# A change to a kernel

A Trainium2 kernel in raw Bass. Each change is traced through the code before it is run; then its result is given, and at the end why.

## The inputs

From the reference program:

~~~python
kernel_name = 'mk_conv_attn_hybrid_d4_conv_nhwc1024_r4_fd8e2f'
~~~

The reference program's inputs, by name, type and shape:

~~~text
x: float32 [8, 16, 16, 256]
L0_conv_w_qkv0: float32 [256, 768]
L0_conv_w_out0: float32 [256, 256]
L0_conv_w_qkv1: float32 [256, 768]
L0_conv_w_out1: float32 [256, 256]
L1_conv_qkv_w: float32 [256, 768]
L1_conv_qkv_b: float32 [768]
L1_conv_proj_w: float32 [256, 256]
L1_conv_proj_b: float32 [256]
L1_conv_rel_pos_h: float32 [111, 16]
L1_conv_rel_pos_w: float32 [55, 16]
L2_attn_wq: float32 [256, 256]
L2_attn_bq: float32 [256]
L2_attn_wk: float32 [256, 256]
L2_attn_bk: float32 [256]
L2_attn_wv: float32 [256, 256]
L2_attn_bv: float32 [256]
L2_attn_wo: float32 [256, 256]
L2_attn_bo: float32 [256]
L2_attn_gamma: float32 [256]
L2_attn_beta: float32 [256]
L2_ffn_Wg: float32 [8, 256]
L2_ffn_gate_bank: float32 [8, 256, 256]
L2_ffn_up_bank: float32 [8, 256, 256]
L2_ffn_down_bank: float32 [8, 256, 256]
L3_attn_w_attn: float32 [256, 768]
L3_attn_b_attn: float32 [768]
L3_attn_w_proj: float32 [256, 256]
L3_attn_b_proj: float32 [256]
L3_ffn_Wg: float32 [8, 256]
L3_ffn_routing_bias: float32 [8]
L3_ffn_W1: float32 [8, 682, 256]
L3_ffn_W2: float32 [8, 682, 256]
L3_ffn_W3: float32 [8, 256, 682]
L3_ffn_Ws1: float32 [682, 256]
L3_ffn_Ws2: float32 [682, 256]
L3_ffn_Ws3: float32 [256, 682]
~~~

## The kernel

This version passes the check below. Parts that the changes do not touch are left out, as marked.

~~~python
from contextlib import ExitStack
import concourse.bass as bass
import numpy as np
from concourse import mybir
F32, R32, BF16 = mybir.dt.float32, mybir.dt.float32r, mybir.dt.bfloat16
ALU = mybir.AluOpType
ACT = mybir.ActivationFunctionType
AX = mybir.AxisListType
P = 128
IMAGES, SIDE, D = 8, 16, 256
SEQ = SIDE * SIDE
TOKENS = IMAGES * SEQ
TILES = TOKENS // P
KD = D // P
HEADS, DH = 16, 16
BLOCK = 512
BLOCKS = TOKENS // BLOCK
# ... lines 18 to 22 left out
class Phase:
    def __init__(self, nc, name):
        self.nc, self.name, self.ctx, self.sems = nc, name, ExitStack(), []
    def sem(self, name):
        s = self.ctx.enter_context(self.nc.semaphore(f"{self.name}_{name}"))
        self.sems.append(s)
        return s
    def sbuf(self, name, shape, dt=F32):
        return self.ctx.enter_context(self.nc.sbuf_tensor(f"{self.name}_{name}", shape, dt))
    def __enter__(self):
        return self
    def __exit__(self, *e):
        if e[0] is None:
# ... lines 36 to 41 left out
class Chain:
    def __init__(self, eng, sem):
        self.eng, self.sem, self.n = eng, sem, 0
    def __call__(self, ins):
# ... lines 46 to 55 stand in the diff
    link(dve.tensor_tensor(t, r, r, ALU.mult))
    link(dve.tensor_tensor(t, t, ve, ALU.mult))
    link(dve.tensor_scalar(t, t, -0.5, 1.5, ALU.mult, ALU.add))
    link(dve.tensor_tensor(r, r, t, ALU.mult))
def normalise(nc, G, name, norm, loads=(), splits=(), stats_there=False, eps=1e-5):
    X, U, RT, ident, ps = G["X"], G["U"], G["RT"], G["ident"], G["psum"]
    gn = norm == "group"
    with Phase(nc, name) as ph:
# ... lines 64 to 71 left out
        transposed, evacuated, stats = ph.sem("transposed"), ph.sem("evacuated"), ph.sem("stats")
        group_in, group_out, var_ready, std_ready = (ph.sem("group_in"), ph.sem("group_out"),
                                                     ph.sem("var_ready"), ph.sem("std_ready"))
        chain, normed = ph.sem("chain"), ph.sem("normed")
        w_loaded, w_hi, w_lo = ph.sem("w_loaded"), ph.sem("w_hi"), ph.sem("w_lo")
        src = X if gn else U
        mean = (lambda t: ME[:, 0, t:t + 1]) if gn else (lambda t: MV[:, t, 0:1])
        def pair(b):
            return ps[:, b % 4, :].rearrange("p (k t) -> p k t", k=KD)
        with nc.Block() as block:
            @block.sync
            def _(sp):
                with nc.allow_non_contiguous_dma("512 biases, one to a partition"):
                    for dst, src in loads:
                        sp.dma_start(dst, src).then_inc(w_loaded, 16)
                if loads:
                    sp.wait_ge(w_loaded, 16 * len(loads))
            @block.gpsimd
            def _(pool):
                for i, (raw, halves) in enumerate(splits):
                    pool.wait_ge(w_hi, i + 1)
                    pool.tensor_tensor(halves[:, 1], raw[:], halves[:, 0], ALU.subtract).then_inc(w_lo, 1)
# ... lines 94 to 110 left out
            def _(act):
                def evacuate():
                    for b in range(IMAGES):
                        act.wait_ge(transposed, b + 1)
                        act.activation(RT[:, :, b * SEQ:(b + 1) * SEQ], pair(b), ACT.Copy).then_inc(evacuated, 1)
                def split_weights():
                    if splits:
                        act.wait_ge(w_loaded, 16 * len(loads))
                    for raw, halves in splits:
                        act.activation(halves[:, 0], raw[:], ACT.Copy).then_inc(w_hi, 1)
# ... lines 121 to 130 left out
            def _(dve):
                link = Chain(dve, chain)
                for t in range(0 if stats_there else TILES):
                    if gn:
                        b, k = t // KD, t % KD
                        dve.wait_ge(evacuated, b + 1)
                        dve.bn_stats(ST[:, t, :], RT[:, k, b * SEQ:(b + 1) * SEQ]).then_inc(stats, 1)
                    else:
                        dve.bn_stats(ST[:, t, :], X[:, t, :]).then_inc(stats, 1)
                made = 0 if stats_there else TILES
                for t in range(TILES):
                    if not stats_there:
# ... lines 143 to 145 left out
                if gn:
# ... lines 147 to 152 left out
                    link(dve.tensor_tensor(VE[:], ME[:, 1, :], TM[:], ALU.subtract))
# ... lines 154 to 158 left out
                for t in range(TILES):
                    if gn:
                        b, k = t // KD, t % KD
                        dst = RT[:, k, b * SEQ:(b + 1) * SEQ]
                        dve.tensor_scalar(dst, dst, mean(t), RS[:, t:t + 1], ALU.subtract, ALU.mult)\
                           .then_inc(normed, 1)
                    else:
                        dve.tensor_scalar(U[:, t, :], X[:, t, :], mean(t), RS[:, t:t + 1],
                                          ALU.subtract, ALU.mult).then_inc(normed, 1)
def project(nc, G, name, jobs, scr_v=None):
    RT, QF, KF, ps = G["RT"], G["QF"], G["KF"], G["psum"]
# ... lines 170 to 179 stand in the diff
        spilled = [ph.sem(f"spilled{u}") for u in range(4)]
# ... lines 181 to 193 stand in the diff
        def v_tiles(n, h):
            _, _, vt, _, _, block = part_of(n)
            return vt[:, 4 * block + 2 * h:4 * block + 2 * h + 2, :]
        with nc.Block() as block:
            @block.sync
            def _(sp):
                for n in range(STEPS):
                    _, _, vt, scr_q, scr_k, block = part_of(n)
                    tokens = slice(block * BLOCK, (block + 1) * BLOCK)
                    for u in range(4):
                        sp.wait_ge(part3, 4 * n + u + 1)
                        dst = (scr_q, scr_k)[u // 2][:, (u % 2) * P:(u % 2 + 1) * P, tokens]
                        sp.dma_start(dst.rearrange("a p n -> p a n"), PT[:, u, :, :]).then_inc(spilled[u], 16)
                    if scr_v is not None:
                        sp.wait_ge(v_ready, 2 * n + 2)
                        dst = scr_v[tokens, :].rearrange("(t p) n -> p t n", p=P)
                        sp.dma_start(dst, vt[:, 4 * block:4 * block + 4, :]).then_inc(v_spilled, 16)
                if scr_v is not None:
                    sp.wait_ge(v_spilled, 16 * STEPS)
                for u in range(4):
                    sp.wait_ge(spilled[u], 16 * STEPS)
# ... lines 215 to 236 stand in the diff
            @block.scalar
            def _(act):
                for n in range(STEPS):
# ... lines 240 to 245 stand in the diff
                            act.activation(feat(u, n), ps[:, u, :], ACT.Copy).then_inc(f_ready, 1)
                    if not bias:
                        for h in range(2):
                            act.wait_ge(v_done, 2 * n + h + 1)
# ... lines 250 to 271 stand in the diff
                        dve.wait_ge(part2, 4 * n + u + 1)
                        dve.tensor_tensor(PT[:, u, 2, :], R1[:, u, :], PT[:, u, 1, :], ALU.subtract).then_inc(part3, 1)
                    if bias:
                        for h in range(2):
                            dve.wait_ge(v_done, 2 * n + h + 1)
                            dve.tensor_tensor(v_tiles(n, h), v_bank(h), part_of(n)[0]["bias_v"][:],
# ... lines 278 to 298 stand in the diff
    K = STACK + SHIFT if softmax else STACK
    RING = 3
    PR = 8
# ... lines 302 to 304 left out
    AT_TURN, AT_DIVIDE, AT_NORMED, AT_SPLIT, AT_OUT = (5, 7, 9, 11, (13, 14)) if softmax else (5, 6, 9, 10, (13, 13))
    TURNS = UNITS // PER_BANK
    with Phase(nc, name) as ph:
        QS = ph.sbuf("q_stack", [P, RING, HEADS, SEQ], BF16)
        KS = ph.sbuf("k_stack", [P, RING, HEADS, SEQ], BF16)
        RL = ph.sbuf("rel_stack", [P, RING, HEADS, SEQ], BF16) if rel else None
        VS = ph.sbuf("v_image", [P, 2, UNITS, 32])
        QK = ph.sbuf("staged", [STACK, 2, HEADS, SEQ], BF16) if rows else None
        VG = ph.sbuf("v_rows", [P, 2, 2, UNITS, DH]) if rows else None
# ... lines 314 to 329 stand in the diff
        per_half = 16 * 2
        def st_bank(u):
            if softmax:
# ... lines 333 to 338 left out
        def index(b, n, k=0):
            return b * n + k
        def load_stack(eng, b, which, with_rel):
            for i, pair in enumerate(PAIRS):
                r = slice(i * DH, (i + 1) * DH)
                for j in which:
                    src = (scr_q, scr_k)[j][pair[j], :, bass.ds(b * SEQ, SEQ)].rearrange("(h c) t -> c h t", c=DH)
                    dst = QK[r, j, :, :] if rows else (QS, KS)[j][r, b % RING, :, :]
                    eng.dma_start(dst, src).then_inc(S["stacked"], 16)
            if with_rel:
                for i in range(6):
                    src = scr_r[i, :, bass.ds(b * SEQ, SEQ)].rearrange("(h c) t -> c h t", c=DH)
                    eng.dma_start(RL[i * DH:(i + 1) * DH, b % RING, :, :], src).then_inc(S["stacked"], 16)
        with nc.Block() as block:
            @block.sync
            def _(sp):
                def hold(sem, value):
                    sp.wait_ge(sem, value)
                    sp.sem_inc(S["sp_steps"], 1)
                def load_v(b):
                    if not (isinstance(b, int) and b == 0):
                        hold(S["v_loaded"], b * 256)
                    for h in range(HEADS):
                        src = scr_v[bass.ds(b * SEQ, SEQ), h * DH:(h + 1) * DH].rearrange("(g s) d -> s g d", s=DH)
                        sp.dma_start(VG[(h % 8) * DH:(h % 8 + 1) * DH, b % 2, h // 8, :, :], src).then_inc(S["v_loaded"], 16)
                def stack(b):
                    hold(S["stacked"], index(b, 16 * n_stack))
# ... lines 366 to 368 left out
                def place_max(b, half):
# ... lines 370 to 372 left out
                    for part in range(2):
                        row = QS[STACK + part:STACK + part + 1, b % RING, half * 8:half * 8 + 8, :]
                        sp.dma_start(row, MR[:, half, part, :]).then_inc(S["max_placed"], 16)
# ... lines 376 to 387 left out
                sp.dma_start(WR[:], wo.rearrange("(k p) n -> p k n", p=P)).then_inc(S["w_loaded"], 16)
                if bo is not None:
                    sp.dma_start(BO[:], bo.partition_broadcast(P)).then_inc(S["w_loaded"], 16)
# ... lines 391 to 408 left out
            def _(pe):
                def stack_there(b):
                    if rows:
                        pe.wait_ge(S["permuted"], index(b, 2, 2))
                    else:
                        pe.wait_ge(S["stacked"], index(b, 16 * n_stack, 16 * n_stack))
                def scores_for_max(b, slot, u):
                    pe.wait_ge(S["s_used"], index(b, UNITS, u + 1))
# ... lines 417 to 422 left out
                    last.then_inc(S["s_done"], 1)
                def turn_max(b, half):
                    pe.wait_ge(S["s_used"], index(b, UNITS, 8 * half + 8 + 2))
                    pe.wait_ge(S["max_ready"], index(b, 2, half))
# ... lines 427 to 429 left out
                    last.then_inc(S["max_turned"], 1)
                def scores(b, slot, u):
                    if u % PER_BANK == 0:
                        pe.wait_ge(S["probs"], index(b, TURNS, u // PER_BANK + 1))
                    if softmax and u % 8 == 0:
                        pe.wait_ge(S["max_placed"], index(b, 2 * per_half, (u // 8 + 1) * per_half))
                    for t in range(2):
                        if softmax:
                            last = pe.matmul(st_bank(u)[:, t, :], cols(KS, K, slot, u, t, P), cols(QS, K, slot, u, 0, SEQ),
                                             start=True, stop=not rel)
                            if rel:
                                last = pe.matmul(st_bank(u)[:, t, :], G["where"][0:STACK, t * P:(t + 1) * P],
                                                 cols(RL, STACK, slot, u, 0, SEQ), start=False, stop=True)
# ... lines 443 to 447 left out
                def values(b, quad, k):
                    if not rows and k % 2 == 0 or not softmax and k != 3:
                        return
                    if k == (0 if rows else 1 if softmax else 3):
                        if quad % 2 == 0:
                            pe.wait_ge(S["cr_ready"], index(b, 2, quad // 2 + 1))
                        pe.wait_ge(S["v_copied"], index(b, 4, quad + 1))
                    n = k + 1 if rows else 4
                    pe.wait_ge(S["probs"], index(b, TURNS, (4 * quad + n) // PER_BANK + ST_BANKS))
                    bank = ps[:, 4, :]
                    for t in (k // 2,) if softmax and not rows else range(2):
                        for j in range(4):
                            u = 4 * quad + (k if rows else j)
                            col = slice(32 * j, 32 * j + 32)
                            if rows:
                                pv = PB[:, u % PR, t, :].rearrange("p (a j s) -> p j a s", j=4, s=DH)[:, j]
                                out = bank[col, (u % 8) * 64:(u % 8) * 64 + 64]
                                last = pe.matmul(out, VS[:, t, u, :], pv, start=t == 0, stop=t == 1)
                            elif softmax:
                                out = bank[col, (quad % 2) * SEQ:(quad % 2 + 1) * SEQ]
                                last = pe.matmul(out, VS[:, t, u, :], PB[:, u % PR, t, :], start=t == 0, stop=t == 1)
                            else:
                                out = bank[col, (quad % 2) * SEQ + t * P:(quad % 2) * SEQ + (t + 1) * P]
                                last = pe.matmul(out, VS[:, t, u, :], PB[:, u % PR, t, 0:P], start=True, stop=True)
                    if k == 3:
                        last.then_inc(S["pv_done"], 1)
# ... lines 474 to 480 stand in the diff
                        last = pe.transpose(ps[:, 5 + t, a * P:(a + 1) * P], CR[:, a, t * P:(t + 1) * P], ident[:])
                    last.then_inc(S["c_turned"], 1)
                def turn_normed(b):
                    pe.wait_ge(S["cn_ready"], index(b, 2, 2))
                    out = ps[:, 5, :].rearrange("p (k t) -> p k t", k=KD)
                    for t in range(2):
                        for k in range(KD):
                            last = pe.transpose(out[:, k, t * P:(t + 1) * P], CN[:, t, k * P:(k + 1) * P], ident[:])
# ... lines 489 to 499 stand in the diff
                    for u in range(UNITS):
                        if softmax and ahead:
                            if u == 0:
# ... lines 503 to 509 left out
                        elif not first:
# ... lines 511 to 515 left out
                        if not first and u in (AT_TURN, AT_TURN + 1):
                            turn_context(i - 1, u - AT_TURN)
                        if not first and u == AT_NORMED:
                            turn_normed(i - 1)
                        for t in range(2):
                            if not first and u == AT_OUT[t]:
                                project_out(i - 1, t)
                stack_there(0)
                if softmax:
                    for u in range(UNITS):
                        scores_for_max(0, 0, u)
                        if u == 9:
# ... lines 528 to 534 stand in the diff
                last = IMAGES - 1
                step(last, last % RING, ahead=False)
                for k in range(4):
                    values(last, 3, k)
                turn_context(last, 0)
                turn_context(last, 1)
                turn_normed(last)
                for t in range(2):
                    project_out(last, t)
            @block.scalar
# ... lines 545 to 550 stand in the diff
                        act.wait_ge(S["c_turned"], index(b, 2, 1))
                    bank = ps[:, 4, :]
                    if rows:
                        src = bank.rearrange("p (g a s) -> p a g s", a=4, s=DH)
                        dst = CR[:, :, half * P:(half + 1) * P].rearrange("p a (g s) -> p a g s", s=DH)
                        act.activation(dst, src, ACT.Copy).then_inc(S["cr_ready"], 1)
                    elif by_columns:
                        for a in range(2):
                            src = bank[:, a * SEQ:(a + 1) * SEQ].rearrange("p (x y) -> p x y", y=SIDE)
                            dst = CR[:, 2 * half + a, :].rearrange("p (y x) -> p x y", x=SIDE)
                            last = act.activation(dst, src, ACT.Copy)
                        last.then_inc(S["cr_ready"], 1)
                    else:
                        act.activation(CR[:, 2 * half:2 * half + 2, :], bank.rearrange("p (a q) -> p a q", a=2),
                                       ACT.Copy).then_inc(S["cr_ready"], 1)
# ... lines 566 to 572 stand in the diff
                            copy_context(i - 1, 1)
                        if u == 12:
                            copy_context(i, 0)
                        if not first and u == AT_SPLIT + 1:
                            split_context(i - 1)
                        if softmax:
                            act.wait_ge(S["st_done"], index(i, UNITS, u + 1))
                            if not (first and u < PR) and u % 4 == 0:
                                act.wait_ge(S["pv_done"], index(i, 4, u // 4 - 1))
                            act.activation(PB[:, u % PR], st_bank(u), ACT.Exp, scale=0.25).then_inc(S["probs"], 1)
                if softmax:
                    act.sem_inc(S["probs"], ST_BANKS)
                step(0, first=True)
                with act.Fori(1, IMAGES) as i:
                    step(i)
                copy_context(IMAGES - 1, 1)
                split_context(IMAGES - 1)
# ... lines 590 to 606 stand in the diff
                    dve.tensor_copy(words[0].rearrange("p g (h s) -> p g h s", s=DH // 2),
                                    words[1].rearrange("p h (g s) -> p g h s", s=DH // 2)).then_inc(S["permuted"], 1)
                def maxima(b, u):
                    dve.wait_ge(S["s_done"], index(b, UNITS, u + 1))
                    dve.tensor_reduce(MX[:, u // 8, :, u % 8], s_bank(u), AX.X, ALU.max).then_inc(S["s_used"], 1)
                def split_max(b, half, first=False):
                    dve.wait_ge(S["max_turned"], index(b, 2, half + 1))
                    if not first:
                        dve.wait_ge(S["max_placed"], index(b, 2 * per_half, (half - 1) * per_half))
                    bank = ps[0:8, 7, half * SEQ:(half + 1) * SEQ]
                    dve.tensor_scalar(MR[:, half, 0, :], bank, -1.0, None, ALU.mult).then_inc(S["neg_hi"], 1)
                    dve.wait_ge(S["neg_hi"], index(b, 2, half + 1))
                    dve.scalar_tensor_tensor(MR[:, half, 1, :], bank, -1.0, MR[:, half, 0, :], ALU.mult,
                                             ALU.subtract).then_inc(S["max_ready"], 1)
                def mask(b, u):
                    dve.wait_ge(S["st_done"], index(b, TURNS, u // 2 + 1))
                    dve.tensor_tensor(PB[:, u % PR:u % PR + 2, :, 0:P], st_bank(u),
                                      masks[:].unsqueeze(1).to_broadcast([P, 2, 2, P]), ALU.mult).then_inc(S["probs"], 1)
                def normalise_context(b, t):
                    dve.wait_ge(S["c_turned"], index(b, 2, t + 2))
                    src = ps[:, 5 + t, :].rearrange("p (h e) -> p h e", e=32)
                    dst = CN[:, t, :].rearrange("p (h e) -> p h e", e=DH)
                    if softmax:
                        dve.reciprocal(IV[:, t, :], src[:, :, DH]).then_inc(S["inv_ready"], 1)
                        dve.wait_ge(S["inv_ready"], index(b, 2, t + 1))
                        dve.tensor_tensor(dst, src[:, :, 0:DH], IV[:, t, :].unsqueeze(2).to_broadcast([P, HEADS, DH]),
# ... lines 633 to 642 stand in the diff
                    dve.tensor_tensor(dst, ps[:, 6, :].rearrange("p (t n) -> p t n", t=2), dst,
                                      ALU.add).then_inc(S["x_ready"], 1)
                    if stats:
                        dve.wait_ge(S["x_ready"], b + 2)
                        for t in range(2):
                            row = G["stats"][:, bass.ds(2 * b + t, 1), :].rearrange("p o n -> p (o n)")
                            src = (U if rows else X)[:, bass.ds(2 * b + t, 1), :].rearrange("p o n -> p (o n)")
                            dve.bn_stats(row, src).then_inc(S["stats"], 1)
                def step(i, first=False, ahead=True, more=True):
                    for u in range(UNITS):
# ... lines 653 to 656 left out
                        if softmax and u == 2:
                            split_max(i, 1, first=first)
                        if not softmax:
                            if not (first and u < PR) and u % 4 == 0:
                                dve.wait_ge(S["pv_done"], index(i, 4, u // 4 - 1))
                            if u % 2 == 0:
                                mask(i, u)
                        if rows and more and u in (11, 13):
                            permute(i + 2, u // 13)
# ... lines 666 to 673 stand in the diff
                    permute(0, 0)
                    permute(0, 1)
                if softmax:
                    for u in range(UNITS):
                        maxima(0, u)
                        if u == 10:
                            split_max(0, 0, first=True)
# ... lines 681 to 687 stand in the diff
                with dve.Fori(1, IMAGES - 2) as i:
                    step(i)
                step(IMAGES - 2, more=False)
                step(IMAGES - 1, ahead=False, more=False)
# ... lines 692 to 698 stand in the diff
                def copy_v(b, quad):
                    dst = VS[:, :, 4 * quad:4 * quad + 4, 0:DH]
                    if rows:
                        if quad == 0:
                            pool.wait_ge(S["v_loaded"], index(b, 256, 256))
                        for t in range(2):
                            last = pool.tensor_copy(dst[:, t], VG[:, b % 2, t, 4 * quad:4 * quad + 4])
                    else:
                        src = vt[:, bass.ds(2 * b, 2), 4 * quad * DH:4 * (quad + 1) * DH]
                        last = pool.tensor_copy(dst, src.rearrange("p t (h e) -> p t h e", e=DH))
                    last.then_inc(S["v_copied"], 1)
                pool.memset(VS[:, :, :, DH:32], 0.0).then_inc(S["setup"], 1)
                pool.wait_ge(S["setup"], 1)
                pool.memset(VS[:, :, :, DH:DH + 1], 1.0).then_inc(S["setup"], 1)
                pool.wait_ge(S["setup"], 2)
                if softmax:
                    for r in range(RING):
                        pool.memset(KS[STACK:STACK + SHIFT, r], 1.0).then_inc(S["setup"], 1)
                        pool.wait_ge(S["setup"], 3 + r)
                for quad in range(4):
                    copy_v(0, quad)
                if bo is not None:
                    pool.wait_ge(S["w_loaded"], 32)
                    for t in range(TILES):
                        dst = (U if rows else X)[:, t, :]
                        last = pool.tensor_tensor(dst, dst, BO[:], ALU.add)
                    last.then_inc(S["biased"], 1)
# ... lines 726 to 729 left out
def relative(nc, G, name, rel_h, rel_w, scr_r):
    QF, ps = G["QF"], G["psum"]
    with Phase(nc, name) as ph:
        T = ph.sbuf("tables", [P, 2, SIDE, P])
        F = ph.sbuf("rel", [P, 2, TOKENS])
        HALF = TOKENS // 2
# ... lines 736 to 738 left out
        zeroed, done, ready = ph.sem("zeroed"), ph.sem("done"), ph.sem("ready")
        placed = [ph.sem(f"placed{axis}") for axis in range(2)]
        part1, rest1, part2, part3 = (ph.sem(s) for s in ("part1", "rest1", "part2", "part3"))
        spilled = [ph.sem(f"spilled{i}") for i in range(SLOTS)]
# ... lines 743 to 754 left out
        with nc.Block() as block:
            @block.sync
            def _(sp):
# ... lines 758 to 762 left out
                for c in range(HALVES):
                    axis, t = UNITS[c // 2]
                    sp.wait_ge(part3, c + 1)
                    dst = scr_r[3 * axis:3 * axis + 3, t * P:(t + 1) * P, c % 2 * HALF:(c % 2 + 1) * HALF]
# ... lines 767 to 782 left out
            def _(act):
                for u, (axis, t) in enumerate(UNITS):
                    if u >= 2:
                        act.wait_ge(rest1, 2 * (u - 1))
                    for g in range(4):
                        act.wait_ge(done, 4 * u + g + 1)
                        src = ps[:, 4 * (u % 2) + g, :].rearrange("p (q b o) -> p q b o", b=IMAGES, o=SIDE)
# ... lines 790 to 817 left out
def route(nc, G, name, wg, bias, n_exp, top, first_col, softmax, scr_g=None):
    RT, GW, ident, ps = G["RT"], G["GW"], G["ident"], G["psum"]
    with Phase(nc, name) as ph:
# ... lines 821 to 830 left out
        loaded, done, ready, turned, chain, shifted, exped = (
# ... lines 832 to 837 left out
        with nc.Block() as block:
# ... lines 839 to 880 left out
            def _(dve):
# ... lines 882 to 898 left out
                dst = GW[:, :, first_col:first_col + n_exp]
# ... lines 900 to 911 left out
def experts(nc, G, name, w, n_exp, n_h, n_rest=0, rest=0, scr_g=None, stats=False):
    X, RT, GW, ps, WR = G["X"], G["RT"], G["GW"], G["psum"], G["w_raw"]
    W1 = KD * n_h * P
# ... lines 915 to 936 left out
    with Phase(nc, name) as ph:
# ... lines 938 to 940 left out
        S = {n: ph.sem(n) for n in names}
# ... lines 942 to 947 left out
        with nc.Block() as block:
            @block.sync
            def _(sp):
# ... lines 951 to 958 left out
                def load(e, r):
                    sp.wait_ge(S["used"], (e - 1) * (BLOCKS * n_h * TT))
                    sp.sem_inc(S["sp_steps"], 1)
                    src = w[e] if isinstance(e, int) else w[bass.ds(e, 1)].rearrange("o p n -> (o p) n")
# ... lines 963 to 970 left out
            def _(pe):
# ... lines 972 to 994 left out
                def expert(e, r):
                    first = isinstance(e, int) and e == 0
# ... lines 997 to 1015 left out
            def _(dve):
                dve.sem_inc(S["hidden"], 2)
                dve.sem_inc(S["added"], TT)
                def add_out(e, n):
# ... lines 1020 to 1024 left out
                    for t in range(TT) if stats and is_last(e) else ():
                        dve.wait_ge(S["added"], (e * BLOCKS + n) * TT + t + 1 + TT)
                        dve.bn_stats(G["stats"][:, n * TT + t, :], X[:, n * TT + t, :]).then_inc(S["stats"], 1)
                def steps(e, n, before):
                    first = before is None
# ... lines 1030 to 1050 left out
def program(nc, A, out):
    scr = {n: nc.dram_tensor(f"scr_{n}", [3, D, TOKENS], BF16, kind="Internal").ap() for n in ("q0", "k0", "q1", "k1")}
    scr["r"] = nc.dram_tensor("scr_r", [6, D, TOKENS], BF16, kind="Internal").ap()
    scr["g"] = nc.dram_tensor("scr_g", [9, TOKENS], F32, kind="Internal").ap()
    scr["v"] = nc.dram_tensor("scr_v", [TOKENS, D], F32, kind="Internal").ap()
    with ExitStack() as ctx:
        def sb(name, shape, dt=F32):
            return ctx.enter_context(nc.sbuf_tensor(name, shape, dt))
        G = {"X": sb("x_tokens", [P, TILES, D]), "U": sb("u_tokens", [P, TILES, D]), "ident": sb("ident", [P, P]),
             "group_avg": sb("group_avg", [P, P]), "mask": sb("mask", [P, 2, P]),
             "stats": sb("stats", [P, TILES, 6]), "where": sb("where", [STACK, SEQ], BF16), "before": sb("before", [P, 8, 8])}
        G["psum"] = ctx.enter_context(nc.psum_tensor("psum", [P, 8, 512], F32))
        X = G["X"]
        with Phase(nc, "load") as ph:
            where32 = ph.sbuf("where32", [STACK, SEQ])
            loaded, cast = ph.sem("loaded"), ph.sem("cast")
            with nc.Block() as block:
                @block.sync
                def _(sp):
                    sp.dma_start(X[:], A["x"].rearrange("b (t y) x c -> (y x) (b t) c", t=2)).then_inc(loaded, 16)
                    sp.dma_start(G["ident"][:], A["c_ident"]).then_inc(loaded, 16)
                    sp.dma_start(G["group_avg"][:], A["c_group"]).then_inc(loaded, 16)
                    sp.dma_start(G["mask"][:], A["c_mask"]).then_inc(loaded, 16)
                    sp.dma_start(where32[:], A["c_where"]).then_inc(loaded, 16)
                    sp.dma_start(G["before"][:], A["c_before"]).then_inc(loaded, 16)
# ... lines 1076 to 1080 left out
        def values_tensor(name):
            vs.close()
            G["v0"] = vs.enter_context(nc.sbuf_tensor(name, [P, TILES, D], F32)) if name else None
        def attention_inputs():
            part = ExitStack()
            for n in ("RT", "QF", "KF"):
                G[n] = part.enter_context(nc.sbuf_tensor(f"{n}_{nc.next_id()}", [P, KD, TOKENS], F32))
            return part
# ... lines 1089 to 1095 stand in the diff
            if bias:
# ... lines 1097 to 1123 stand in the diff
        values_tensor(None)
        def feed_forward(n, wg, bias, n_exp, top, first_col, softmax, w, hidden, stats):
            n_h, rest = divmod(hidden, P)
# ... lines 1127 to 1129 left out
            with ExitStack() as part:
                G["GW"] = part.enter_context(nc.sbuf_tensor(f"gates{n}", [P, TILES, first_col + n_exp], F32))
                G["RT"] = part.enter_context(nc.sbuf_tensor(f"x_norm{n}", [P, KD, TOKENS], F32))
                G["w_raw"] = part.enter_context(nc.sbuf_tensor(f"w_raw{n}", [P, 2, w.shape[2]], F32))
                if n_rest:
                    G["gate_rows"] = part.enter_context(nc.sbuf_tensor(f"gate_rows{n}", [P, n_rest, TOKENS], F32))
                normalise(nc, G, f"n{n}", "layer", [(G["w_raw"][:, 0, :], w[0])])
                route(nc, G, f"g{n}", wg, bias, n_exp, top, first_col, softmax, scr_g)
                experts(nc, G, f"e{n}", w, cols, n_h, n_rest, rest, scr_g, stats=stats)
        feed_forward(4, A["L2_ffn_Wg"], None, 8, 1, 0, False, A["w_ffn2"], FFN2_HIDDEN, True)
# ... lines 1140 to 1147 stand in the diff
        feed_forward(6, A["L3_ffn_Wg"], A["L3_ffn_routing_bias"], 8, 4, 1, True, A["w_ffn3"], FFN3_HIDDEN, False)
        store(nc, G, out)
def store(nc, G, out):
    with Phase(nc, "store") as ph:
        stored = ph.sem("stored")
# ... lines 1153 to 1157 left out
def affine_norm(nc, G, name, gamma, beta, eps=1e-5):
    X, U = G["X"], G["U"]
    with Phase(nc, name) as ph:
        GB = ph.sbuf("gamma_beta", [P, 2, D])
# ... lines 1162 to 1164 left out
        loaded, chain, var_ready, std_ready, scaled, with_beta = (
            ph.sem(s) for s in ("loaded", "chain", "var_ready", "std_ready", "scaled", "with_beta"))
        with nc.Block() as block:
            @block.sync
            def _(sp):
                for i, v in enumerate((gamma, beta)):
# ... lines 1171 to 1226 left out
    n, _, hidden = w1.shape
# ... lines 1228 to 1251 left out
~~~

## The check

Each version is built for the chip and then run in the instruction-level simulator with its race detector on. The run must end, and the outputs must be finite and agree with the reference within bounds. A version can fail by a data race, a semaphore race, a deadlock, NaN or inf, wrong values, a read of memory that it has not written, or a refusal by the build. The simulator fills memory that was never written with NaN and refuses most reads of bytes that still belong to an earlier tile.

## Change 1, to the kernel above

~~~diff
--- before.py
+++ after.py
@@ -46,10 +46,9 @@
         self.n += 1
         ins.then_inc(self.sem, 1)
         self.eng.wait_ge(self.sem, self.n)
-def split_matmuls(eng, out, lhs, rhs, n_k):
-    terms = [(k, a, b) for k in range(n_k) for a, b in ((0, 0), (0, 1), (1, 0))]
-    for i, (k, a, b) in enumerate(terms):
-        last = eng.matmul(out, lhs(a, k), rhs(b, k), start=i == 0, stop=i == len(terms) - 1)
+def matmuls(eng, out, lhs, rhs, n_k):
+    for k in range(n_k):
+        last = eng.matmul(out, lhs(k), rhs(k), start=k == 0, stop=k == n_k - 1)
     return last
 def inverse_root(dve, link, root, ve, r, t):
     link(dve.reciprocal(r, root))
@@ -170,10 +169,11 @@
     with Phase(nc, name) as ph:
         bias = "bias_qk" in jobs[0][0]
         STEPS = BLOCKS * len(jobs)
-        XS = ph.sbuf("x_split", [P, 2, 2, KD, BLOCK], R32)
+        turned = any(by_columns for _, by_columns, *_ in jobs)
+        XS = ph.sbuf("x_columns", [P, 2, KD, BLOCK]) if turned else None
         PT = ph.sbuf("parts", [P, 4, 3, BLOCK], BF16)
         R1 = ph.sbuf("rest", [P, 4, BLOCK])
-        x_hi, x_lo = ph.sem("x_hi"), ph.sem("x_lo")
+        x_turned = ph.sem("x_turned")
         qk_done, f_ready, part1, rest1, part2, part3 = (
             ph.sem(s) for s in ("qk_done", "f_ready", "part1", "rest1", "part2", "part3"))
         v_done, v_ready = ph.sem("v_done"), ph.sem("v_ready")
@@ -181,13 +181,12 @@
         v_spilled = ph.sem("v_spilled")
         def part_of(n):
             return jobs[n // BLOCKS] + (n % BLOCKS,)
-        def blocks(n):
+        TURNED = BLOCKS * sum(by_columns for _, by_columns, *_ in jobs)
+        def tokens_of(n, k, t0, t1):
             _, by_columns, _, _, _, block = part_of(n)
-            if not by_columns:
-                return [(RT[:, :, block * BLOCK:(block + 1) * BLOCK], lambda a: XS[:, n % 2, a])]
-            return [(RT[:, :, b * SEQ:(b + 1) * SEQ].rearrange("p k (y x) -> p k x y", x=SIDE),
-                     lambda a, h=b % 2: XS[:, n % 2, a, :, h * SEQ:(h + 1) * SEQ].rearrange("p k (x y) -> p k x y", y=SIDE))
-                    for b in (2 * block, 2 * block + 1)]
+            if by_columns:
+                return XS[:, n % 2, k, t0:t1]
+            return RT[:, k, block * BLOCK + t0:block * BLOCK + t1]
         def feat(u, n):
             block = n % BLOCKS
             return (QF, KF)[u // 2][:, u % 2, block * BLOCK:(block + 1) * BLOCK]
@@ -215,22 +214,22 @@
             @block.tensor
             def _(pe):
                 for n in range(STEPS):
-                    s, WS = n % 2, part_of(n)[0]["split"]
-                    pe.wait_ge(x_hi, n + 1)
-                    pe.wait_ge(x_lo, n + 1)
+                    W = part_of(n)[0]["raw"]
+                    if n < TURNED:
+                        pe.wait_ge(x_turned, n + 1)
                     for u in range(4):
                         if n:
                             pe.wait_ge(f_ready, 4 * (n - 1) + u + 1)
-                        split_matmuls(pe, ps[:, u, :], lambda a, k: WS[:, a, k, u * P:(u + 1) * P],
-                                      lambda a, k: XS[:, s, a, k, :], KD).then_inc(qk_done, 1)
+                        matmuls(pe, ps[:, u, :], lambda k: W[:, k, u * P:(u + 1) * P],
+                                lambda k: tokens_of(n, k, 0, BLOCK), KD).then_inc(qk_done, 1)
                     for h in range(2):
                         if n:
                             pe.wait_ge(v_ready, 2 * (n - 1) + h + 1)
                         for j in range(2):
                             t0 = (2 * h + j) * P
-                            last = split_matmuls(pe, ps[:, 4 + h, j * D:(j + 1) * D],
-                                                 lambda a, k: XS[:, s, a, k, t0:t0 + P],
-                                                 lambda a, k: WS[:, a, k, 2 * D:3 * D], KD)
+                            last = matmuls(pe, ps[:, 4 + h, j * D:(j + 1) * D],
+                                           lambda k: tokens_of(n, k, t0, t0 + P),
+                                           lambda k: W[:, k, 2 * D:3 * D], KD)
                         last.then_inc(v_done, 1)
             def v_bank(h):
                 return ps[:, 4 + h, :].rearrange("p (t n) -> p t n", t=2)
@@ -240,6 +239,8 @@
                     W = part_of(n)[0]
                     for u in range(4):
                         act.wait_ge(qk_done, 4 * n + u + 1)
+                        if n >= BLOCKS:
+                            act.wait_ge(rest1, 4 * (n - BLOCKS) + u + 1)
                         if bias:
                             act.activation(feat(u, n), ps[:, u, :], ACT.Identity, bias=W["bias_qk"][:, u:u + 1]).then_inc(f_ready, 1)
                         else:
@@ -250,22 +251,26 @@
                             act.activation(v_tiles(n, h), v_bank(h), ACT.Copy).then_inc(v_ready, 1)
             @block.vector
             def _(dve):
-                def split_block(n):
+                def turn_block(n):
                     if n >= 2:
                         dve.wait_ge(v_done, 2 * (n - 1))
-                    for src, split in blocks(n):
-                        last = dve.tensor_copy(split(0), src)
-                    last.then_inc(x_hi, 1)
-                split_block(0)
-                split_block(1)
+                    block = part_of(n)[5]
+                    for h in range(2):
+                        b = 2 * block + h
+                        src = RT[:, :, b * SEQ:(b + 1) * SEQ].rearrange("p k (y x) -> p k x y", x=SIDE)
+                        dst = XS[:, n % 2, :, h * SEQ:(h + 1) * SEQ].rearrange("p k (x y) -> p k x y", y=SIDE)
+                        last = dve.tensor_copy(dst, src)
+                    last.then_inc(x_turned, 1)
+                for n in range(min(2, TURNED)):
+                    turn_block(n)
                 for n in range(STEPS):
                     for u in range(4):
                         dve.wait_ge(f_ready, 4 * n + u + 1)
                         if n:
                             dve.wait_ge(spilled[u], 16 * n)
                         dve.tensor_copy(PT[:, u, 0, :], feat(u, n)).then_inc(part1, 1)
-                    if n + 2 < STEPS:
-                        split_block(n + 2)
+                    if n + 2 < TURNED:
+                        turn_block(n + 2)
                     for u in range(4):
                         dve.wait_ge(rest1, 4 * n + u + 1)
                         dve.tensor_copy(PT[:, u, 1, :], R1[:, u, :]).then_inc(part2, 1)
@@ -278,21 +283,12 @@
                                               ALU.add).then_inc(v_ready, 1)
             @block.gpsimd
             def _(pool):
-                def split_block(n):
-                    pool.wait_ge(x_hi, n + 1)
-                    for src, split in blocks(n):
-                        last = pool.tensor_tensor(split(1), src, split(0), ALU.subtract)
-                    last.then_inc(x_lo, 1)
-                split_block(0)
-                split_block(1)
                 for n in range(STEPS):
                     for u in range(4):
                         pool.wait_ge(part1, 4 * n + u + 1)
                         if n:
                             pool.wait_ge(part3, 4 * (n - 1) + u + 1)
                         pool.tensor_tensor(R1[:, u, :], feat(u, n), PT[:, u, 0, :], ALU.subtract).then_inc(rest1, 1)
-                    if n + 2 < STEPS:
-                        split_block(n + 2)
 def attend(nc, G, name, kind, vt, scr_q, scr_k, wo, bo=None, scr_v=None, scr_r=None, by_columns=False, stats=False):
     X, U, ident, ps, masks = G["X"], G["U"], G["ident"], G["psum"], G["mask"]
     softmax, rel, rows = kind != "linear", kind == "rel", kind == "rows"
@@ -314,16 +310,15 @@
         PB = ph.sbuf("probs", [P, PR, 2, SEQ])
         CR = ph.sbuf("context_raw", [P, 4, SEQ])
         CN = ph.sbuf("context", [P, 2, D])
-        CT = ph.sbuf("context_t", [P, 2, KD, SEQ], R32)
+        CT = ph.sbuf("context_t", [P, KD, SEQ])
         IV = ph.sbuf("inv_sum", [P, 2, HEADS])
         MX = ph.sbuf("maxima", [P, 2, 2, 8])
         MR = ph.sbuf("max_rows", [8, 2, 2, SEQ], BF16)
         WR = ph.sbuf("wo_raw", [P, KD, D])
-        WS = ph.sbuf("wo_split", [P, 2, KD, D], R32)
         BO = ph.sbuf("bo", [P, D])
-        names = ["w_loaded", "w_hi", "w_lo", "stacked", "v_loaded", "v_copied", "s_done", "s_used", "max_turned",
+        names = ["w_loaded", "stacked", "v_loaded", "v_copied", "s_done", "s_used", "max_turned",
                  "neg_hi", "max_ready", "max_placed", "st_done", "probs", "pv_done", "cr_ready", "c_turned",
-                 "inv_ready", "cn_ready", "cn_turned", "ct_hi", "ct_lo", "out_done", "x_ready", "setup", "biased",
+                 "inv_ready", "cn_ready", "cn_turned", "ct_ready", "out_done", "x_ready", "setup", "biased",
                  "permuted", "stats", "sp_steps"]
         S = {n: ph.sem(n) for n in names}
         n_stack = 2 * len(PAIRS) + (6 if rel else 0)
@@ -474,7 +469,7 @@
                 def turn_context(b, t):
                     if t == 0:
                         pe.wait_ge(S["cr_ready"], index(b, 2, 2 + 1))
-                        pe.wait_ge(S["ct_lo"], index(b, 1, 1))
+                        pe.wait_ge(S["ct_ready"], index(b, 1, 1))
                     else:
                         pe.wait_ge(S["x_ready"], index(b, 1, 1))
                     for a in range(4):
@@ -489,11 +484,9 @@
                     last.then_inc(S["cn_turned"], 1)
                 def project_out(b, t):
                     if t == 0:
-                        pe.wait_ge(S["ct_hi"], b + 1)
-                        pe.wait_ge(S["ct_lo"], b + 1 + 1)
-                    last = split_matmuls(pe, ps[:, 6, t * D:(t + 1) * D],
-                                         lambda a, k: CT[:, a, k, t * P:(t + 1) * P],
-                                         lambda a, k: WS[:, a, k, :], KD)
+                        pe.wait_ge(S["ct_ready"], b + 1 + 1)
+                    last = matmuls(pe, ps[:, 6, t * D:(t + 1) * D], lambda k: CT[:, k, t * P:(t + 1) * P],
+                                   lambda k: WR[:, k, :], KD)
                     if t == 1:
                         last.then_inc(S["out_done"], 1)
                 def step(i, slot, first=False, ahead=True):
@@ -528,7 +521,7 @@
                             turn_max(0, 0)
                 pe.wait_ge(S["setup"], RING + 2 if softmax else 2)
                 step(0, 0, first=True)
-                pe.wait_ge(S["w_lo"], 1)
+                pe.wait_ge(S["w_loaded"], 16 * (1 + (bo is not None)))
                 with pe.Fori(0, (IMAGES - 2) // RING) as turn:
                     for j in range(1, 1 + RING):
                         step(turn * RING + j, j % RING)
@@ -545,6 +538,7 @@
             def _(act):
                 load_stack(act, 0, (1,), False)
                 act.sem_inc(S["cr_ready"], 1)
+                act.sem_inc(S["ct_ready"], 1)
                 def copy_context(b, half):
                     act.wait_ge(S["pv_done"], index(b, 4, 2 * half + 2))
                     if half == 0:
@@ -566,7 +560,7 @@
                 def split_context(b):
                     act.wait_ge(S["cn_turned"], b + 1)
                     act.wait_ge(S["out_done"], b + 1)
-                    act.activation(CT[:, 0], ps[:, 5, :].rearrange("p (k t) -> p k t", k=KD), ACT.Copy).then_inc(S["ct_hi"], 1)
+                    act.activation(CT[:], ps[:, 5, :].rearrange("p (k t) -> p k t", k=KD), ACT.Copy).then_inc(S["ct_ready"], 1)
                 def step(i, first=False):
                     for u in range(UNITS):
                         if not first and u == 4:
@@ -590,17 +584,11 @@
             @block.vector
             def _(dve):
                 dve.sem_inc(S["s_used"], 2)
-                dve.sem_inc(S["ct_lo"], 1)
                 dve.sem_inc(S["x_ready"], 1)
                 dve.sem_inc(S["c_turned"], 1)
                 dve.sem_inc(S["out_done"], 1)
                 if not softmax:
                     dve.sem_inc(S["probs"], ST_BANKS)
-                def split_weights():
-                    dve.wait_ge(S["w_loaded"], 16 * (1 + (bo is not None)))
-                    dve.tensor_copy(WS[:, 0], WR[:]).then_inc(S["w_hi"], 1)
-                    dve.wait_ge(S["w_hi"], 1)
-                    dve.tensor_tensor(WS[:, 1], WR[:], WS[:, 0], ALU.subtract).then_inc(S["w_lo"], 1)
                 def permute(b, j):
                     dve.wait_ge(S["stacked"], index(b, 16 * n_stack, 16 * n_stack))
                     words = [t.bitcast(mybir.dt.int32) for t in ((QS, KS)[j][0:STACK, b % RING], QK[:, j])]
@@ -633,10 +621,6 @@
                                           ALU.mult).then_inc(S["cn_ready"], 1)
                     else:
                         dve.tensor_copy(dst, src[:, :, 0:DH]).then_inc(S["cn_ready"], 1)
-                def split_context(b):
-                    dve.wait_ge(S["ct_hi"], b + 1)
-                    dve.tensor_tensor(CT[:, 1], ps[:, 5, :].rearrange("p (k t) -> p k t", k=KD), CT[:, 0],
-                                      ALU.subtract).then_inc(S["ct_lo"], 1)
                 def add_out(b):
                     dve.wait_ge(S["out_done"], b + 2)
                     dst = (U if rows else X)[:, bass.ds(2 * b, 2), :]
@@ -666,8 +650,6 @@
                         if not first and u == AT_DIVIDE:
                             normalise_context(i - 1, 0)
                             normalise_context(i - 1, 1)
-                        if not first and u == AT_SPLIT:
-                            split_context(i - 1)
                     if not first:
                         add_out(i - 1)
                 if rows:
@@ -681,7 +663,6 @@
                 if rows:
                     permute(1, 0)
                     permute(1, 1)
-                split_weights()
                 step(0, first=True)
                 if bo is not None:
                     dve.wait_ge(S["biased"], 1)
@@ -692,7 +673,6 @@
                 last = IMAGES - 1
                 normalise_context(last, 0)
                 normalise_context(last, 1)
-                split_context(last)
                 add_out(last)
             @block.gpsimd
             def _(pool):
@@ -1089,7 +1069,8 @@
         def projection(part, name, wqkv, bias=None):
             def sb(n, shape, dt=F32):
                 return part.enter_context(nc.sbuf_tensor(f"{name}_{n}", shape, dt))
-            raw, W, loads, col = sb("w_raw", [P, KD, 3 * D]), {"split": sb("w_split", [P, 2, KD, 3 * D], R32)}, [], 0
+            raw, W, loads, col = sb("w_raw", [P, KD, 3 * D]), {}, [], 0
+            W["raw"] = raw
             for w in wqkv:
                 loads.append((raw[:, :, col:col + w.shape[1]], w.rearrange("(k p) n -> p k n", p=P)))
                 col += w.shape[1]
@@ -1097,27 +1078,27 @@
                 W["bias_qk"], W["bias_v"] = sb("bias_qk", [P, 4]), sb("bias_v", [P, 2, D])
                 loads += [(W["bias_qk"][:, 2 * i:2 * i + 2], b.rearrange("(u p) -> p u", p=P)) for i, b in enumerate(bias[:2])]
                 loads += [(W["bias_v"][:, i, :], bias[2].partition_broadcast(P)) for i in range(2)]
-            return W, loads, [(raw, W["split"])]
+            return W, loads
         values_tensor("v0")
         with attention_inputs() as part:
-            W0, loads0, splits0 = projection(part, "p0", [A["L0_conv_w_qkv0"]])
-            W1, loads1, splits1 = projection(part, "p1", [A["L0_conv_w_qkv1"]])
-            normalise(nc, G, "n0", "group", loads0 + loads1, splits0 + splits1)
+            W0, loads0 = projection(part, "p0", [A["L0_conv_w_qkv0"]])
+            W1, loads1 = projection(part, "p1", [A["L0_conv_w_qkv1"]])
+            normalise(nc, G, "n0", "group", loads0 + loads1)
             project(nc, G, "p0", [(W0, True, G["v0"], scr["q0"], scr["k0"]), (W1, False, G["U"], scr["q1"], scr["k1"])])
         attend(nc, G, "a0", "linear", G["v0"], scr["q0"], scr["k0"], A["L0_conv_w_out0"], by_columns=True)
         attend(nc, G, "a1", "linear", G["U"], scr["q1"], scr["k1"], A["L0_conv_w_out1"])
         with attention_inputs() as part:
             b = A["L1_conv_qkv_b"]
-            W, loads, splits = projection(part, "p2", [A["L1_conv_qkv_w"]], (b[0:D], b[D:2 * D], b[2 * D:3 * D]))
-            normalise(nc, G, "n2", "group", loads, splits)
+            W, loads = projection(part, "p2", [A["L1_conv_qkv_w"]], (b[0:D], b[D:2 * D], b[2 * D:3 * D]))
+            normalise(nc, G, "n2", "group", loads)
             project(nc, G, "p2", [(W, False, G["v0"], scr["q0"], scr["k0"])])
             relative(nc, G, "r2", A["rel_h"], A["rel_w"], scr["r"])
         attend(nc, G, "a2", "rel", G["v0"], scr["q0"], scr["k0"], A["L1_conv_proj_w"], A["L1_conv_proj_b"], scr_r=scr["r"],
                stats=True)
         with attention_inputs() as part:
-            W, loads, splits = projection(part, "p3", [A["L2_attn_wq"], A["L2_attn_wk"], A["L2_attn_wv"]],
+            W, loads = projection(part, "p3", [A["L2_attn_wq"], A["L2_attn_wk"], A["L2_attn_wv"]],
                                           (A["L2_attn_bq"], A["L2_attn_bk"], A["L2_attn_bv"]))
-            normalise(nc, G, "n3", "layer", loads, splits, stats_there=True)
+            normalise(nc, G, "n3", "layer", loads, stats_there=True)
             project(nc, G, "p3", [(W, False, G["v0"], scr["q0"], scr["k0"])], scr["v"])
         attend(nc, G, "a3", "rows", G["v0"], scr["q0"], scr["k0"], A["L2_attn_wo"], A["L2_attn_bo"], scr_v=scr["v"])
         affine_norm(nc, G, "f3", A["L2_attn_gamma"], A["L2_attn_beta"])
@@ -1140,8 +1121,8 @@
         values_tensor("v5")
         with attention_inputs() as part:
             b = A["L3_attn_b_attn"]
-            W, loads, splits = projection(part, "p5", [A["L3_attn_w_attn"]], (b[0:D], b[D:2 * D], b[2 * D:3 * D]))
-            normalise(nc, G, "n5", "layer", loads, splits, stats_there=True)
+            W, loads = projection(part, "p5", [A["L3_attn_w_attn"]], (b[0:D], b[D:2 * D], b[2 * D:3 * D]))
+            normalise(nc, G, "n5", "layer", loads, stats_there=True)
             project(nc, G, "p5", [(W, False, G["v0"], scr["q0"], scr["k0"])])
         attend(nc, G, "a5", "heads", G["v0"], scr["q0"], scr["k0"], A["L3_attn_w_proj"], A["L3_attn_b_proj"])
         values_tensor(None)
~~~

### Trace

1. The hunks in diff order.
   - Helper: `split_matmuls` (three terms per k) becomes `matmuls` (one term per k).
   - `project` setup: R32 `x_split` goes, and F32 `x_columns` [P,2,KD,512] exists only if a job is by columns. `x_hi`/`x_lo` become `x_turned`. `blocks` becomes `TURNED` and `tokens_of`.
   - `project` PE: operands are `W["raw"]` with RT or XS, and output goes to banks 0-5.
   - `project` ACT: a new wait on `rest1` when n >= BLOCKS.
   - `project` DVE: `turn_block` replaces `split_block`. Pool: its `split_block` is gone.
   - `attend` tensors: CT becomes F32 [P,KD,SEQ], the WS split is gone, `ct_hi`/`ct_lo` become `ct_ready`, and `w_hi`/`w_lo` are gone.
   - `attend` PE waits: `turn_context`, `project_out`, and `w_loaded` before the Fori.
   - `attend` ACT: seeds `ct_ready` and writes all of CT. DVE: `split_weights`, `split_context` and the `ct_lo` seed are removed.
   - `program`: `projection` returns (W, loads), and `normalise` gets no splits.

2. Shapes and legality. BLOCKS = 2048/512 = 4. In q/k, the stationary `W[:, k, u*P:(u+1)*P]` is 128x128 F32. The moving operand `tokens_of(n, k, 0, 512)` is 128x512 F32, and the output is 512 fp32, one 2 KiB bank. In V, the stationary is 128 tokens, the moving is `W[:, k, 512:768]` and the output 256 columns. Both operands are F32, as in the untouched `VS` by `PB` matmul. The flags for KD = 2 are start at k=0 and stop at k=1. The second V group (j=1) starts in the bank where j=0 has finished. The Trainium skill's PSUM page says that start clears bits and not data, so the j=0 columns survive.

3. Who writes `raw` before PE reads it? `loads` in `normalise` DMAs into `raw[:, :, col:...]`. p0 has one tensor of 768 columns for each job, and p3 has three of 256, so every column is filled. Without splits, ACT no longer waits for `w_loaded`, but `sp.wait_ge(w_loaded, 16 * len(loads))` waits for the full total, 32 for p0. PE reads in a later phase. The body of the phase exit is left out. `feed_forward` already calls `normalise` with loads and no splits into `w_raw`, so that call shape is not new. The unused `w_hi`/`w_lo` in `normalise` have no waiter on the printed lines once `splits` is empty.

4. `x_turned` counts, phase p0: jobs are (True, False), so TURNED = 4 and STEPS = 8. `part_of(n)[5]` is the block, because a job tuple has five entries.
   - DVE turns n=0 and n=1 up front, making the count 1, then 2. PE n=0 waits for 1.
   - At DVE step 0, `turn_block(2)` rewrites slot 0 after `v_done` >= 2, meaning both halves of PE step 0. `turn_block(3)` waits for 4.
   - At DVE step 2, n+2 = 4 is not below 4, so turning stops. PE step 3 waits for 4, which is reached. Steps 4-7 read RT directly with no wait.
   
   The q/k matmuls of step 0 also read slot 0. Matmuls complete in program order by the TensorE page, so `v_done` covers them. The two copies of one turn share a single increment on the second, and the VectorE queue is strict FIFO; the removed split copies signalled in the same form. The skill warns about same-engine reads after writes, but no DVE instruction reads XS. In p2, p3 and p5, XS is None, TURNED is 0, and `tokens_of` never touches XS.

5. Does any instruction write RT during `project`? ACT writes QF/KF and, without a bias, the v tiles; DVE writes XS, PT and, with a bias, the v tiles; and pool writes R1. The v tiles go to v0 or U. None of these is RT.

6. The removed pool split tied PE step n to pool step n-2, since `x_lo` followed `rest1`. What depended on it? `feat(u, n)` uses n % BLOCKS, so step 4 overwrites step 0's features. Their readers are the DVE copy (`part1`) and the pool subtraction (`rest1`, after its `part1` wait). The new `act.wait_ge(rest1, 4*(n-BLOCKS)+u+1)` gives 1 at n=4, u=0 and 16 at n=7, u=3. That count covers the pool read directly and the DVE read through `part1`. The single-job phases never reuse a block. PT is guarded by `spilled[u]` at 16n, and R1 by `part3`; both lines remain.

7. Can the new wait close a cycle? ACT step 4 needs pool step 0. Pool step 0 needs DVE's `part1` of step 0, which needs ACT's `f_ready` of step 0. DVE step 0 also waits for `v_done` 2, which PE reaches after q/k. PE step 1's V part needs `v_ready` 1 and 2 from ACT step 0. Every edge points to an earlier step, so there is no cycle.

8. `attend`, `ct_ready`. ACT seeds 1, and `split_context(b)` brings it to b+2. `turn_context(b,0)` waits for b+1: at b=0 the seed, at b=1 a count of 2 after CT(0), at b=7 a count of 8. The wait protects bank 5, whose last reader is now ACT's copy of the normed transposes. The DVE reader is gone. `project_out(b,0)` waits for b+2, so CT(b) is complete. ACT's overwrite of CT waits for `out_done` b+1, which is the seed plus b projections, so `project_out(b-1)` has finished. Seed and increments both come from ACT, as with `cr_ready`.

9. Could `out_done`'s DVE seed now race with PE's increment, since PE no longer waits on a DVE-seeded `ct_lo`? PE's first `out_done` needs `ct_ready` 2. That follows ACT's `out_done` >= 1 wait, which only the DVE seed can meet. The order is kept.

10. Waits lost with DVE `split_context`: `ct_hi` b+1. Afterwards DVE runs `add_out(b)`, which has its own `out_done` b+2 wait for bank 6. For bank 6 writes, `turn_context(b,1)` waits for `x_ready` b+1. `project_out(b)` follows `turn_normed(b)`, which waits for `cn_ready` 2b+2 after DVE has read banks 5 and 6. CN is rewritten only after `c_turned` from a PE instruction behind `turn_normed(b-1)`. `permute(i+2)` reuses the slot of i-1. On the printed lines DVE's `s_done` waits track PE, though the step lines that call `maxima` are left out; the removed wait sat at u = 11 concerning CT only.

11. Lost with `split_weights`: DVE's `w_loaded` wait. WR is now read by PE, which waits for 16 or 32 before the Fori. Its first `project_out(0)` is in step 1, after that wait. Both DMAs share the semaphore, and the wait is for their total. BO's reader, pool, has its own wait for 32. DVE previously waited for this same count before its step 0, so sp must issue these DMAs early enough.

12. Schedule check for `project_out(i-1,0)`. With softmax PE is at u=13 and ACT's copy at u=12. In the linear kind they are at 13 and 11. ACT's position is unchanged and one DVE hop is removed, so no longer chain arises.

13. Names: the printed lines contain no remaining `split_matmuls`, `ct_lo`, `ct_hi` or `W["split"]`. The bodies of `relative`, `route` and `experts` are partly left out, so a call there cannot be excluded. Space only shrinks. Full F32 products should be at least as accurate as the three-term split.

14. Weighing: no fault was found. The riskiest new access is ACT's overwrite of QF/KF at step 4, closed by `act.wait_ge(rest1, 4 * (n - BLOCKS) + u + 1)`. Next is PE's bank 5 write, closed by `ct_ready` b+1. The forecast is that the version passes.

Verdict before the run: it passes the check (chance of passing: 88 in 100).

### Result

The version passed the check. It also gave the right result on a Trainium2 chip.

## Why change 1 passed

A near version failed with a data race:

~~~text
RaceCondition: Single-core race (core 0)
WRITE(QF_93) without proper synchronization with prior op READ(QF_93) which is Pool instruction #10, but this WRITE is only synchronized with Pool instructions through #9.
Prior Instruction I-902 :  PL TensorTensor wait:S[p0_part3]>=1 out=[dt.float32@p0_rest_set:[[2048, 128], [1, 512]]] in=[dt.float32@QF_93_set+512:[[4096, 128], [1, 512]], dt.bfloat16@p0_parts_set:[[6144, 128], [1, 512]]] op=AluOpType.subtract  update:S[p0_rest1]++1
[cut]
~~~

From that version to this one:

~~~diff
--- before.py
+++ after.py
@@ -240,4 +240,6 @@
                     for u in range(4):
                         act.wait_ge(qk_done, 4 * n + u + 1)
+                        if n >= BLOCKS:
+                            act.wait_ge(rest1, 4 * (n - BLOCKS) + u + 1)
                         if bias:
                             act.activation(feat(u, n), ps[:, u, :], ACT.Identity, bias=W["bias_qk"][:, u:u + 1]).then_inc(f_ready, 1)
~~~

In p0, `feat(u, n)` picks its columns by `n % BLOCKS`, so steps 4 to 7 overwrite the QF/KF blocks of steps 0 to 3, which Pool reads in `R1 = feat - PT`. The removed Pool `split_block` used to order this: PE step n waited for `x_lo` n + 1, issued after Pool's subtractions of step n - 2. The added `act.wait_ge(rest1, 4 * (n - BLOCKS) + u + 1)` replaces that order.

The near version lacks only this wait. Its message names a Pool read at `QF_93_set+512` with `p0_part3`>=1, which is step 1, u = 0. The later write to the same columns is likely ACT's at step 5, u = 0; the message does not print that instruction.

Step 4 was still covered there. PE step 3 waits for `x_turned` 4, and DVE makes that copy in its step 1, after the `rest1` waits of step 0. From step 5 nothing covers Pool's step 1. In this version the wait asks for `rest1` 5 there, the count that read raises. The deciding rule comes from the code and the message: within a phase, an engine's write needs a wait that follows every earlier read of the same bytes by another engine.

The trace in hindsight. The forecast was right. Step 6 decided it: it found the order lost with the Pool split and checked the new wait from 1 to 16. Step 14 pointed to step 4, where `x_turned` also gives the order; the wait is first indispensable at step 5.

False in step 7: "Every edge points to an earlier step"; `part1` and `f_ready` link engines within one step, still without a cycle. False in step 10: "sat at u = 11 concerning CT only"; it sat at 10 in the linear kind, and the removed block also read bank 5.

Step 3 (phase exit), step 10 (`maxima` calls), step 11 (when sp issues the loads) and step 13 (hidden calls, accuracy) rested on left-out lines or a guess; the pass settles them for the checked run, accuracy only as agreement with the reference within bounds.

To carry over. When a preprocessing stage is removed from a multi-engine loop that reuses blocks, list the readers its semaphores ordered indirectly, and check the reuse at each later step, since leftover waits may cover only the first one.
